# A change to a kernel

A Trainium2 kernel in Tile for eight cores. Each change is traced through the code before it is run; then its result is given, and at the end why.

## The kernel

This version passes the check below. Lines that stand in the diff are not repeated here, as marked.

~~~python
import math
from concourse import bass, mybir
from concourse.masks import make_identity
# ... lines 4 to 20 stand in the diff
        "x": (shard, None, None),
# ... lines 22 to 332 stand in the diff
~~~

## The check

Each version is built for the chip and then run in the instruction-level simulator with its race detector on. The run must end, and the outputs must be finite and agree with the reference within bounds. A version can fail by a data race, a semaphore race, a deadlock, NaN or inf, wrong values, a read of memory that it has not written, or a refusal by the build. The simulator fills memory that was never written with NaN and refuses most reads of bytes that still belong to an earlier tile. Tile gives a tile its slot at its first write; tiles of one tag take their slots in the order in which the code first writes them, while other ready work may be reordered; a deadlock over slots is found when the kernel is built.

## Change 1, to the kernel above

~~~diff
--- before.py
+++ after.py
@@ -4,17 +4,20 @@
 ACT = mybir.ActivationFunctionType
 ALU = mybir.AluOpType
 AX = mybir.AxisListType
+ENG = mybir.EngineType
 BF = mybir.dt.bfloat16
 F32 = mybir.dt.float32
 U32 = mybir.dt.uint32
-PSUM = bass.MemoryType.PSUM
 P = 128
 N = 1024
 NB = 8
+NC = 4
+CW = 256
 E = 8
 L = 5
 CORES = [list(range(8))]
 LN_EPS = 1e-5
+EXP_LN_SET = "natural_log_exp_and_others"
 def input_shard_spec():
     shard = ("core_a", "core_b", "hbm")
     return {
@@ -22,311 +25,341 @@
         "adj": (shard, None, None),
         "nodemask": (shard, None),
     }
-def rstd_of(nc, pool, var, n, neghalf, name):
-    ve = pool.tile([P, n], F32, name=name + "_ve")
-    rs = pool.tile([P, n], F32, name=name + "_rs")
-    nc.vector.tensor_scalar(ve[:], var, LN_EPS, None, op0=ALU.add)
-    nc.gpsimd.tensor_tensor(rs[:], ve[:], neghalf[:, :n], op=ALU.pow)
-    return rs
 def kernel(tc, ins, outs):
     nc = tc.nc
     out = outs[0]
     mm = nc.tensor.matmul
+    V = nc.vector
+    S = nc.scalar
+    G = nc.gpsimd
     with (
         tc.sbuf_pool(name="const", bufs=1) as const,
         tc.sbuf_pool(name="work", bufs=2) as work,
+        tc.psum_pool(name="psum", bufs=1) as psum,
     ):
+        def ps(tag, shape, dt=F32):
+            bufs = {"A": 2, "G": 4, "M": 2}[tag]
+            return psum.tile(shape, dt, name="ps" + tag, tag=tag, bufs=bufs)
+        S.preload_act_table_set(EXP_LN_SET)
         xs = const.tile([P, NB, P], BF, name="xs")
-        nc.sync.dma_start(xs[:], ins["x"][0].rearrange("(p b) d -> p b d", b=NB))
-        adj = const.tile([P, NB, N], BF, name="adj")
+        nc.sync.dma_start(xs[:], ins["x"][0].rearrange("(b p) d -> p b d", p=P))
+        wg = const.tile([P, L, P], BF, name="wg")
+        S.dma_start(wg[:], ins["L0_gnn_weight"].rearrange("l d e -> d l e"))
+        adj = [const.tile([P, 2, N], BF, name=f"adj{q}") for q in range(4)]
         adj_src = ins["adj"][0].rearrange("(b p) j -> p b j", p=P)
+        nc.sync.dma_start(adj[0][:], adj_src[:, 0:2, :])
+        nc.sync.dma_start(adj[1][:], adj_src[:, 2:4, :])
         wih = const.tile([P, 3, P], BF, name="wih")
         whh = const.tile([P, 3, P], BF, name="whh")
-        nc.scalar.dma_start(wih[:], ins["L0_gnn_w_ih"].rearrange("(g c) d -> c g d", c=P))
-        nc.scalar.dma_start(whh[:], ins["L0_gnn_w_hh"].rearrange("(g c) d -> c g d", c=P))
-        bias_rows = const.tile([6, P], BF, name="bias_rows")
-        nc.scalar.dma_start(bias_rows[0:3, :], ins["L0_gnn_b_ih"].rearrange("(g c) -> g c", c=P))
-        nc.scalar.dma_start(bias_rows[3:6, :], ins["L0_gnn_b_hh"].rearrange("(g c) -> g c", c=P))
-        wg = const.tile([P, L, P], BF, name="wg")
-        nc.scalar.dma_start(wg[:], ins["L0_gnn_weight"].rearrange("l d e -> d l e"))
-        for b in range(NB):
-            nc.sync.dma_start(adj[:, b, :], adj_src[:, b, :])
-        mask = const.tile([P, NB], BF, name="mask")
-        nc.scalar.dma_start(mask[:], ins["nodemask"][0].rearrange("(p b) -> p b", b=NB))
-        wr = const.tile([P, E], BF, name="wr")
-        nc.scalar.dma_start(wr[:], ins["L0_ffn_Wr"][:, :])
-        rows = const.tile([1, 2 * P + E], BF, name="rows")
-        nc.scalar.dma_start(rows[:, 0:P], ins["L0_ffn_gamma"][:].unsqueeze(0))
-        nc.scalar.dma_start(rows[:, P : 2 * P], ins["L0_ffn_beta"][:].unsqueeze(0))
-        nc.scalar.dma_start(rows[:, 2 * P :], ins["L0_ffn_br"][:].unsqueeze(0))
-        b1r = const.tile([E, 2, P], BF, name="b1r")
-        nc.scalar.dma_start(b1r[:], ins["L0_ffn_b1"].rearrange("e (g f) -> e g f", f=P))
-        b2r = const.tile([E, P], BF, name="b2r")
-        nc.scalar.dma_start(b2r[:], ins["L0_ffn_b2"][:, :])
+        S.dma_start(wih[:], ins["L0_gnn_w_ih"].rearrange("(g c) d -> c g d", c=P))
+        nc.sync.dma_start(adj[2][:], adj_src[:, 4:6, :])
+        S.dma_start(whh[:], ins["L0_gnn_w_hh"].rearrange("(g c) d -> c g d", c=P))
+        nc.sync.dma_start(adj[3][:], adj_src[:, 6:8, :])
         w1 = const.tile([P, E, 2 * P], BF, name="w1")
         nc.sync.dma_start(w1[:], ins["L0_ffn_W1"].rearrange("e d f -> d e f"))
         w2 = const.tile([P, E, 2, P], BF, name="w2")
         nc.sync.dma_start(w2[:], ins["L0_ffn_W2"].rearrange("e (g f) d -> f e g d", f=P))
+        maskT = const.tile([P, N], BF, name="maskT")
+        nc.sync.dma_start(maskT[:], ins["nodemask"][:, :].broadcast_to([P, N]))
         ident = const.tile([P, P], BF, name="ident")
         make_identity(nc, ident[:])
-        identf = const.tile([P, P], F32, name="identf")
-        make_identity(nc, identf[:])
+        mean_w = const.tile([P, P], BF, name="mean_w")
+        V.memset(mean_w[:], 1.0 / P)
+        eps = const.tile([P, 1], F32, name="eps")
+        V.memset(eps[:], LN_EPS)
         ones_row = const.tile([1, P], BF, name="ones_row")
-        nc.vector.memset(ones_row[:], 1.0)
-        neghalf = const.tile([P, NB], F32, name="neghalf")
-        nc.gpsimd.memset(neghalf[:], -0.5)
+        V.memset(ones_row[:], 1.0)
+        bias_rows = const.tile([6, P], BF, name="bias_rows")
+        G.dma_start(bias_rows[0:3, :], ins["L0_gnn_b_ih"].rearrange("(g c) -> g c", c=P))
+        G.dma_start(bias_rows[3:6, :], ins["L0_gnn_b_hh"].rearrange("(g c) -> g c", c=P))
+        rows = const.tile([1, 2 * P + E], BF, name="rows")
+        G.dma_start(rows[:, 0:P], ins["L0_ffn_gamma"][:].unsqueeze(0))
+        G.dma_start(rows[:, P : 2 * P], ins["L0_ffn_beta"][:].unsqueeze(0))
+        G.dma_start(rows[:, 2 * P :], ins["L0_ffn_br"][:].unsqueeze(0))
+        b1r = const.tile([E, 2, P], BF, name="b1r")
+        G.dma_start(b1r[:], ins["L0_ffn_b1"].rearrange("e (g f) -> e g f", f=P))
+        b2r = const.tile([E, P], BF, name="b2r")
+        G.dma_start(b2r[:], ins["L0_ffn_b2"][:, :])
+        wr = const.tile([P, E], BF, name="wr")
+        G.dma_start(wr[:], ins["L0_ffn_Wr"][:, :])
+        neghalf = const.tile([P, 4], F32, name="neghalf")
+        G.memset(neghalf[:], -0.5)
         econst = const.tile([P, E], F32, name="econst")
-        nc.gpsimd.memset(econst[:], math.e)
+        G.memset(econst[:], math.e)
+        ones8 = const.tile([E, P], BF, name="ones8")
+        G.memset(ones8[:], 1.0)
+        def layernorm_T(src, dst, accum=None):
+            pmean = ps("M", [P, CW])
+            mm(pmean[:], lhsT=mean_w[:], rhs=src, start=True, stop=True)
+            xc = work.tile([P, CW], BF, name="xc", bufs=3)
+            V.tensor_tensor(xc[:], src, pmean[:], op=ALU.subtract)
+            sq = work.tile([P, CW], BF, name="sq", bufs=3)
+            V.tensor_tensor(sq[:], xc[:], xc[:], op=ALU.mult)
+            pvar = ps("M", [P, CW])
+            mm(pvar[:], lhsT=mean_w[:], rhs=sq[:], start=True, stop=True)
+            ln = work.tile([P, CW], F32, name="ln", bufs=3)
+            S.activation(ln[:], pvar[:], ACT.Ln, bias=eps[:])
+            rs = work.tile([P, CW], F32, name="rs", bufs=3)
+            S.activation(rs[:], ln[:], ACT.Exp, scale=-0.5)
+            if accum is None:
+                V.tensor_tensor(dst, xc[:], rs[:], op=ALU.mult)
+            else:
+                V.scalar_tensor_tensor(dst, xc[:], 1.0, rs[:], op0=ALU.mult, op1=ALU.mult, accum_out=accum)
+        xT = [const.tile([P, CW], BF, name=f"xT{c}") for c in range(NC)]
+        hT = [work.tile([P, CW], BF, name=f"hT{c}") for c in range(NC)]
+        for c in range(NC):
+            px = ps("G", [P, 2, P], BF)
+            for k in range(2):
+                nc.tensor.transpose(px[:, k, :], xs[:, 2 * c + k, :], ident[:])
+            V.tensor_copy(xT[c][:], px[:].rearrange("p k q -> p (k q)"))
+            layernorm_T(xT[c][:], hT[c][:])
+        S.preload_act_table(ACT.Sigmoid)
         wihT = const.tile([P, 3, P], BF, name="wihT")
         whhT = const.tile([P, 3, P], BF, name="whhT")
-        bias = const.tile([P, 6], F32, name="bias")
+        for src, dst in ((wih, wihT), (whh, whhT)):
+            pt = ps("G", [P, 3, P], BF)
+            for g in range(3):
+                nc.tensor.transpose(pt[:, g, :], src[:, g, :], ident[:])
+            S.copy(dst[:], pt[:])
+        pb = ps("G", [P, 22])
+        mm(pb[:, 0:6], lhsT=bias_rows[:], rhs=ident[0:6, 0:6], start=True, stop=True)
+        for g in range(2):
+            mm(pb[:, 6 + 8 * g : 14 + 8 * g], lhsT=b1r[:, g, :], rhs=ident[0:E, 0:E], start=True, stop=True)
+        bias = const.tile([P, 22], F32, name="bias")
+        V.tensor_copy(bias[:], pb[:])
         brz = const.tile([P, 2], F32, name="brz")
-        b1T = const.tile([P, 2, E], F32, name="b1T")
-        gb = const.tile([P, 2 * P + E], F32, name="gb")
-        hT = const.tile([P, N], BF, name="hT0")
-        with tc.psum_pool(name="ps0", bufs=1) as ps0:
-            pt = ps0.tile([P, 6, P], BF, name="pt")
-            for g in range(3):
-                nc.tensor.transpose(pt[:, g, :], wih[:, g, :], ident[:])
-                nc.tensor.transpose(pt[:, 3 + g, :], whh[:, g, :], ident[:])
-            nc.vector.tensor_copy(wihT[:], pt[:, 0:3, :])
-            nc.vector.tensor_copy(whhT[:], pt[:, 3:6, :])
-            pb = ps0.tile([P, 32], F32, name="pb")
-            mm(pb[:, 0:6], lhsT=bias_rows[:], rhs=ident[0:6, 0:6], start=True, stop=True)
-            for g in range(2):
-                mm(pb[:, 8 + 8 * g : 16 + 8 * g], lhsT=b1r[:, g, :], rhs=ident[0:E, 0:E], start=True, stop=True)
-            nc.vector.tensor_copy(bias[:], pb[:, 0:6])
-            nc.vector.tensor_tensor(brz[:], bias[:, 0:2], bias[:, 3:5], op=ALU.add)
-            nc.vector.tensor_copy(b1T[:], pb[:, 8:24].rearrange("p (g e) -> p g e", e=E))
-            pg = ps0.tile([P, 2 * P + E], F32, name="pg")
-            mm(pg[:], lhsT=ones_row[:], rhs=rows[:], start=True, stop=True)
-            nc.scalar.copy(gb[:], pg[:])
-            st = work.tile([P, NB, 6], F32, name="st")
-            mv = work.tile([P, NB, 2], F32, name="mv")
-            for b in range(NB):
-                nc.vector.bn_stats(st[:, b, :], xs[:, b, :])
-                nc.vector.bn_aggr(mv[:, b, :], st[:, b, :])
-            rs = rstd_of(nc, work, mv[:, :, 1], NB, neghalf, "ln1")
-            xn = const.tile([P, NB, P], BF, name="xn")
-            for b in range(NB):
-                nc.vector.tensor_scalar(
-                    xn[:, b, :], xs[:, b, :], mv[:, b, 0:1], rs[:, b : b + 1], op0=ALU.subtract, op1=ALU.mult
+        V.tensor_tensor(brz[:], bias[:, 0:2], bias[:, 3:5], op=ALU.add)
+        b1T = bias[:, 6:22].rearrange("p (g e) -> p g e", e=E)
+        pg = ps("G", [P, 2 * P])
+        mm(pg[:], lhsT=ones_row[:], rhs=rows[:, 0 : 2 * P], start=True, stop=True)
+        gb = const.tile([P, 2 * P], BF, name="gb")
+        S.copy(gb[:], pg[:])
+        wrf = const.tile([P, E], F32, name="wrf")
+        V.tensor_scalar(wrf[:], wr[:], 1.0 / N, None, op0=ALU.mult)
+        amat = [const.tile([P, 2, N], BF, name=f"amat{q}") for q in range(4)]
+        for q in range(4):
+            V.tensor_scalar(amat[q][:], adj[q][:], 0.0, None, op0=ALU.not_equal)
+        x1T = [const.tile([P, CW], BF, name=f"x1T{c}") for c in range(NC)]
+        def message(l, c, h):
+            pm = ps("M", [P, 2, P])
+            for k in range(2):
+                mm(pm[:, k, :], lhsT=h[c][:, k * P : (k + 1) * P], rhs=wg[:, l, :], start=True, stop=True)
+            ms = work.tile([P, 2, P], BF, name=f"ms{c}")
+            if c % 2 == 0:
+                V.tensor_copy(ms[:], pm[:])
+            else:
+                S.copy(ms[:], pm[:])
+            return ms
+        def aggregate(pa, j, c, ms):
+            for k in range(2):
+                mm(
+                    pa[j][:], lhsT=ms[:, k, :], rhs=amat[c][:, k, j * 512 : (j + 1) * 512],
+                    start=(c == 0 and k == 0), stop=(c == NC - 1 and k == 1),
                 )
-            hv = hT[:].rearrange("d (p b) -> d p b", b=NB)
-            for g in range(2):
-                px = ps0.tile([P, 4, P], BF, name=f"px{g}")
-                for k in range(4):
-                    nc.tensor.transpose(px[:, k, :], xn[:, 4 * g + k, :], ident[:])
-                nc.scalar.copy(hv[:, :, 4 * g : 4 * g + 4], px[:].rearrange("d b p -> d p b"))
-        amat = const.tile([P, NB, N], BF, name="amat")
-        for b in range(NB):
-            nc.vector.tensor_scalar(amat[:, b, :], adj[:, b, :], 0.0, None, op0=ALU.not_equal)
-        with tc.psum_pool(name="psg", bufs=1) as psg:
-            for l in range(L):
-                ms = work.tile([P, NB, P], BF, name="ms")
-                for g in range(2):
-                    pm = psg.tile([P, 4, P], F32, name=f"pm{g}")
-                    for k in range(4):
-                        b = 4 * g + k
-                        mm(pm[:, k, :], lhsT=hT[:, b * P : (b + 1) * P], rhs=wg[:, l, :], start=True, stop=True)
-                    nc.vector.tensor_copy(ms[:, 4 * g : 4 * g + 4, :], pm[:])
-                pa = [psg.tile([P, 512], F32, name=f"pa{j}") for j in range(2)]
-                for g in range(2):
-                    for j in range(2):
-                        for k in range(4):
-                            b = 4 * g + k
-                            mm(
-                                pa[j][:], lhsT=ms[:, b, :], rhs=amat[:, b, j * 512 : (j + 1) * 512],
-                                start=(b == 0), stop=(b == NB - 1),
-                            )
-                hn_new = work.tile([P, N], BF, name="hT")
-                for j in range(2):
-                    js = slice(j * 512, (j + 1) * 512)
-                    ag = work.tile([P, 512], BF, name=f"ag{j}")
-                    nc.scalar.copy(ag[:], pa[j][:])
-                    pr = psg.tile([P, 512], F32, name="pr")
-                    pz = psg.tile([P, 512], F32, name="pz")
-                    pi = psg.tile([P, 512], F32, name="pi")
-                    ph = psg.tile([P, 512], F32, name="ph")
-                    mm(pr[:], lhsT=whhT[:, 0, :], rhs=hT[:, js], start=True, stop=False)
-                    mm(pz[:], lhsT=whhT[:, 1, :], rhs=hT[:, js], start=True, stop=False)
-                    mm(ph[:], lhsT=whhT[:, 2, :], rhs=hT[:, js], start=True, stop=True)
-                    mm(pr[:], lhsT=wihT[:, 0, :], rhs=ag[:], start=False, stop=True)
-                    mm(pz[:], lhsT=wihT[:, 1, :], rhs=ag[:], start=False, stop=True)
-                    mm(pi[:], lhsT=wihT[:, 2, :], rhs=ag[:], start=True, stop=True)
-                    r = work.tile([P, 512], BF, name=f"r{j}")
-                    z = work.tile([P, 512], BF, name=f"z{j}")
-                    nc.scalar.activation(r[:], pr[:], ACT.Sigmoid, bias=brz[:, 0:1])
-                    nc.scalar.activation(z[:], pz[:], ACT.Sigmoid, bias=brz[:, 1:2])
-                    t = work.tile([P, 512], BF, name=f"t{j}")
-                    nc.vector.scalar_tensor_tensor(t[:], ph[:], bias[:, 5:6], r[:], op0=ALU.add, op1=ALU.mult)
-                    t2 = work.tile([P, 512], BF, name=f"t2{j}")
-                    nc.vector.tensor_tensor(t2[:], pi[:], t[:], op=ALU.add)
-                    nn = work.tile([P, 512], BF, name=f"nn{j}")
-                    nc.scalar.activation(nn[:], t2[:], ACT.Tanh, bias=bias[:, 2:3])
-                    zh = work.tile([P, 512], BF, name=f"zh{j}")
-                    nc.gpsimd.tensor_tensor(zh[:], z[:], hT[:, js], op=ALU.mult)
-                    zc = work.tile([P, 512], BF, name=f"zc{j}")
-                    nc.vector.tensor_scalar(zc[:], z[:], -1.0, 1.0, op0=ALU.mult, op1=ALU.add)
-                    v = work.tile([P, 512], BF, name=f"v{j}")
-                    nc.vector.tensor_tensor(v[:], zc[:], nn[:], op=ALU.mult)
-                    nc.vector.tensor_tensor(hn_new[:, js], v[:], zh[:], op=ALU.add)
-                hT = hn_new
-        x1 = const.tile([P, NB, P], F32, name="x1")
-        xn2 = const.tile([P, NB, P], BF, name="xn2")
-        xn2T = const.tile([P, NB, P], BF, name="xn2T")
-        hsum = work.tile([P, 2], F32, name="hsum")
-        with tc.psum_pool(name="ps1", bufs=1) as ps1:
-            hb = hT[:].rearrange("d (p b) -> d b p", b=NB)
-            maskf = work.tile([P, NB], F32, name="maskf")
-            nc.vector.tensor_copy(maskf[:], mask[:])
-            st2 = work.tile([P, NB, 6], F32, name="st2")
-            mv2 = work.tile([P, NB, 2], F32, name="mv2")
-            for g in range(2):
-                px = ps1.tile([P, 4, P], BF, name=f"ph{g}")
-                for k in range(4):
-                    b = 4 * g + k
-                    nc.tensor.transpose(px[:, k, :], hb[:, b, :], ident[:])
-                    nc.vector.scalar_tensor_tensor(
-                        x1[:, b, :], px[:, k, :], maskf[:, b : b + 1], xs[:, b, :], op0=ALU.mult, op1=ALU.add
+        def gate_h(c, h):
+            prz = ps("G", [P, 2, CW])
+            pih = ps("G", [P, 2, CW])
+            mm(prz[:, 0, :], lhsT=whhT[:, 0, :], rhs=h[c][:], start=True, stop=False, skip_group_check=True)
+            mm(prz[:, 1, :], lhsT=whhT[:, 1, :], rhs=h[c][:], start=False, stop=False, skip_group_check=True)
+            mm(pih[:, 1, :], lhsT=whhT[:, 2, :], rhs=h[c][:], start=True, stop=True, skip_group_check=True)
+            return prz, pih
+        def gate_i(prz, pih, ag):
+            mm(prz[:, 0, :], lhsT=wihT[:, 0, :], rhs=ag, start=False, stop=False, skip_group_check=True)
+            mm(prz[:, 1, :], lhsT=wihT[:, 1, :], rhs=ag, start=False, stop=True, skip_group_check=True)
+            mm(pih[:, 0, :], lhsT=wihT[:, 2, :], rhs=ag, start=False, stop=True, skip_group_check=True)
+        def update(l, c, prz, pih, h):
+            r = work.tile([P, CW], BF, name=f"r{c}")
+            z = work.tile([P, CW], BF, name=f"z{c}")
+            S.activation(r[:], prz[:, 0, :], ACT.Sigmoid, bias=brz[:, 0:1])
+            S.activation(z[:], prz[:, 1, :], ACT.Sigmoid, bias=brz[:, 1:2])
+            t = work.tile([P, CW], BF, name=f"t{c}")
+            V.scalar_tensor_tensor(t[:], pih[:, 1, :], bias[:, 5:6], r[:], op0=ALU.add, op1=ALU.mult)
+            t2 = work.tile([P, CW], BF, name=f"t2{c}")
+            V.tensor_tensor(t2[:], pih[:, 0, :], t[:], op=ALU.add)
+            nn = work.tile([P, CW], BF, name=f"nn{c}")
+            S.activation(nn[:], t2[:], ACT.Tanh, bias=bias[:, 2:3])
+            zh = work.tile([P, CW], BF, name=f"zh{c}")
+            G.tensor_tensor(zh[:], z[:], h[c][:], op=ALU.mult)
+            zc = work.tile([P, CW], BF, name=f"zc{c}")
+            V.tensor_scalar(zc[:], z[:], -1.0, 1.0, op0=ALU.mult, op1=ALU.add)
+            if l == L - 1:
+                cs = slice(c * CW, (c + 1) * CW)
+                zcm = work.tile([P, CW], BF, name=f"zcm{c}")
+                V.tensor_tensor(zcm[:], zc[:], maskT[:, cs], op=ALU.mult)
+                zhm = work.tile([P, CW], BF, name=f"zhm{c}")
+                G.tensor_tensor(zhm[:], zh[:], maskT[:, cs], op=ALU.mult)
+                zhx = work.tile([P, CW], BF, name=f"zhx{c}")
+                G.tensor_tensor(zhx[:], zhm[:], xT[c][:], op=ALU.add)
+                zc, zh, dst = zcm, zhx, x1T[c]
+            else:
+                dst = work.tile([P, CW], BF, name=f"hT{c}")
+            v = work.tile([P, CW], BF, name=f"v{c}")
+            V.tensor_tensor(v[:], zc[:], nn[:], op=ALU.mult)
+            V.tensor_tensor(dst[:], v[:], zh[:], op=ALU.add)
+            return dst
+        for l in range(L):
+            pa = [ps("A", [P, 512]) for j in range(2)]
+            ms = [None] * NC
+            for c in range(2):
+                ms[c] = message(l, c, hT)
+                aggregate(pa, 0, c, ms[c])
+                aggregate(pa, 1, c, ms[c])
+            for c in range(2, 4):
+                ms[c] = message(l, c, hT)
+                aggregate(pa, 0, c, ms[c])
+            new = [None] * NC
+            for j in range(2):
+                cc = (2 * j, 2 * j + 1)
+                gates = [gate_h(c, hT) for c in cc]
+                ag = []
+                for i, c in enumerate(cc):
+                    a = work.tile([P, CW], BF, name=f"ag{c}")
+                    if i == 0:
+                        S.copy(a[:], pa[j][:, 0:CW])
+                    else:
+                        V.tensor_copy(a[:], pa[j][:, CW:])
+                    ag.append(a)
+                for i, c in enumerate(cc):
+                    gate_i(*gates[i], ag[i][:])
+                if j == 0:
+                    aggregate(pa, 1, 2, ms[2])
+                    aggregate(pa, 1, 3, ms[3])
+                for i, c in enumerate(cc):
+                    new[c] = update(l, c, *gates[i], hT)
+            hT = new
+        S.preload_act_table_set(EXP_LN_SET)
+        xn2T = [const.tile([P, 512], BF, name=f"xn2T{q}") for q in range(2)]
+        hsum = const.tile([P, NC], F32, name="hsum")
+        for c in range(NC):
+            layernorm_T(x1T[c][:], xn2T[c // 2][:, (c % 2) * CW : (c % 2 + 1) * CW], accum=hsum[:, c : c + 1])
+        hs = work.tile([P, 1], F32, name="hs")
+        V.tensor_reduce(hs[:], hsum[:], axis=AX.X, op=ALU.add)
+        pl = ps("M", [P, E])
+        mm(pl[:], lhsT=ones_row[:], rhs=rows[:, 2 * P :], start=True, stop=False)
+        mm(pl[:], lhsT=hs[:].broadcast_to([P, P]), rhs=wrf[:], start=False, stop=True)
+        nmx = work.tile([P, 1], F32, name="nmx")
+        V.tensor_reduce(nmx[:], pl[:], axis=AX.X, op=ALU.max, negate=True)
+        ex = work.tile([P, E], F32, name="ex")
+        sm = work.tile([P, 1], F32, name="sm")
+        S.activation(ex[:], pl[:], ACT.Exp, bias=nmx[:], accum_out=sm[:])
+        ri = work.tile([P, 1], F32, name="ri")
+        V.reciprocal(ri[:], sm[:])
+        rw = work.tile([P, E], F32, name="rw")
+        V.tensor_scalar(rw[:], ex[:], ri[:], None, op0=ALU.mult)
+        S.preload_act_table(ACT.Gelu)
+        rwall = work.tile([P, 8, E], F32, name="rwall")
+        with tc.collective(replica_groups=CORES, shared_outs=[rwall[:]], sems=1) as cc:
+            inc = cc.remote_dma_broadcast_einops(rwall[:], rw[:], remote_sem=cc.sems[0], repeat="R p f -> S p R f")
+            cc.wait_inc(cc.sems[0], inc, acquire=[rwall[:]])
+        x1b = const.tile([P, 2, 4, P], BF, name="x1b")
+        x1v = [t[:].rearrange("d (p b) -> d b p", b=4) for t in x1T]
+        for q in range(2):
+            px = ps("G", [P, 4, P], BF)
+            for b in range(4):
+                for k in range(2):
+                    nc.tensor.transpose(px[64 * k : 64 * k + 64, b, :], x1v[2 * q + k][:, b, :], ident[:])
+            V.tensor_tensor(
+                x1b[:, q], px[:], gb[:, P:].unsqueeze(1).broadcast_to([P, 4, P]), op=ALU.add
+            )
+        load = work.tile([P, E], F32, name="load")
+        V.tensor_reduce(load[:], rwall[:].rearrange("p r e -> p e r"), axis=AX.X, op=ALU.add)
+        cap = float(math.ceil(8 * N * 1.25 / E))
+        sc = work.tile([P, E], F32, name="sc")
+        V.reciprocal(sc[:], load[:])
+        V.tensor_scalar(sc[:], sc[:], cap / N, 1.0, op0=ALU.mult, op1=ALU.min)
+        ss = work.tile([P, E], F32, name="ss")
+        V.tensor_tensor(ss[:], rw[:], sc[:], op=ALU.mult)
+        top = work.tile([P, 8], F32, name="top")
+        V.max(top[:], ss[:])
+        idx = work.tile([P, 8], U32, name="idx")
+        V.max_index(idx[:], top[:], ss[:])
+        sh = work.tile([P, E], F32, name="sh")
+        V.tensor_scalar(sh[:], top[:], top[:, 0:1], None, op0=ALU.subtract)
+        ex2 = work.tile([P, E], F32, name="ex2")
+        G.tensor_tensor(ex2[:], econst[:], sh[:], op=ALU.pow)
+        sm2 = work.tile([P, 1], F32, name="sm2")
+        V.tensor_reduce(sm2[:], ex2[:], axis=AX.X, op=ALU.add)
+        ri2 = work.tile([P, 1], F32, name="ri2")
+        V.reciprocal(ri2[:], sm2[:])
+        df = work.tile([P, 1], F32, name="df")
+        V.tensor_tensor(df[:], ex2[:, 0:1], ex2[:, 1:2], op=ALU.subtract)
+        th = work.tile([P, 1], F32, name="th")
+        ri2h = work.tile([P, 1], F32, name="ri2h")
+        V.tensor_scalar(ri2h[:], ri2[:], 0.5, None, op0=ALU.mult)
+        S.activation(th[:], df[:], ACT.Tanh, scale=ri2h[:])
+        tw = work.tile([P, 2], F32, name="tw")
+        V.tensor_scalar(tw[:, 0:1], th[:], 0.5, 0.5, op0=ALU.mult, op1=ALU.add)
+        V.tensor_scalar(tw[:, 1:2], th[:], -0.5, 0.5, op0=ALU.mult, op1=ALU.add)
+        wd = work.tile([P, E], F32, name="wd")
+        wd1 = work.tile([P, E], F32, name="wd1")
+        V.tensor_scalar(wd1[:], ss[:], top[:, 0:1], tw[:, 0:1], op0=ALU.is_equal, op1=ALU.mult)
+        V.tensor_scalar(wd[:], ss[:], top[:, 1:2], tw[:, 1:2], op0=ALU.is_equal, op1=ALU.mult)
+        V.tensor_tensor(wd[:], wd[:], wd1[:], op=ALU.add)
+        wdd = work.tile([E, E], F32, name="wdd")
+        V.tensor_tensor(wdd[:], wd[0:E, :], ident[0:E, 0:E], op=ALU.mult)
+        wcol = work.tile([E, 1], F32, name="wcol")
+        V.tensor_reduce(wcol[:], wdd[:], axis=AX.X, op=ALU.add)
+        b2w = work.tile([E, P], BF, name="b2w")
+        V.tensor_scalar(b2w[:], b2r[:], wcol[:], None, op0=ALU.mult)
+        e_pe = []
+        b1s = []
+        w2s = []
+        for k in range(2):
+            e_pe.append(nc.tensor.value_load(idx[0:1, k : k + 1], min_val=0, max_val=E - 1))
+            e_dv = V.value_load(idx[0:1, k : k + 1], min_val=0, max_val=E - 1)
+            bk = work.tile([P, 2], F32, name=f"b1s{k}")
+            V.tensor_copy(bk[:].unsqueeze(2), b1T[:, :, bass.ds(e_dv, 1)])
+            b1s.append(bk)
+            wk = work.tile([P, 2, P], BF, name=f"w2s{k}")
+            V.tensor_scalar(
+                wk[:].unsqueeze(1), w2[:, bass.ds(e_dv, 1), :, :], tw[:, k : k + 1], None, op0=ALU.mult
+            )
+            w2s.append(wk)
+        every = [const.tile([P, 8, 512], BF, name=f"every{q}") for q in range(2)]
+        out_v = out.rearrange("r (q p b) d -> q p r (b d)", q=2, b=4)
+        hids = []
+        for q in range(2):
+            hid = const.tile([P, 4, 512], BF, name=f"hid{q}")
+            for k in range(2):
+                for f in range(2):
+                    pf = ps("G", [P, 512])
+                    mm(
+                        pf[:],
+                        lhsT=w1[:, bass.ds(e_pe[k], 1), f * P : (f + 1) * P].rearrange("p o f -> p (o f)"),
+                        rhs=xn2T[q][:], start=True, stop=True,
                     )
-                    nc.vector.bn_stats(st2[:, b, :], x1[:, b, :])
-                    nc.vector.bn_aggr(mv2[:, b, :], st2[:, b, :])
-            rs2 = rstd_of(nc, work, mv2[:, :, 1], NB, neghalf, "ln2")
-            for g in range(2):
-                pxt = ps1.tile([P, 4, P], BF, name=f"pxt{g}")
-                for k in range(4):
-                    b = 4 * g + k
-                    nc.vector.tensor_scalar(
-                        xn2[:, b, :], x1[:, b, :], mv2[:, b, 0:1], rs2[:, b : b + 1],
-                        op0=ALU.subtract, op1=ALU.mult,
-                    )
-                    nc.tensor.transpose(pxt[:, k, :], xn2[:, b, :], ident[:])
-                nc.scalar.activation(
-                    xn2T[:, 4 * g : 4 * g + 4, :], pxt[:], ACT.Copy, accum_out=hsum[:, g : g + 1]
+                    S.activation(hid[:, 2 * k + f, :], pf[:], ACT.Gelu, bias=b1s[k][:, f : f + 1])
+            hids.append(hid)
+        for q in range(2):
+            hv = hids[q][:].rearrange("f n (p b) -> f n b p", b=4)
+            xv = xn2T[q][:].rearrange("d (p b) -> d b p", b=4)
+            py = ps("A", [P, 4, P])
+            st = work.tile([P, 4, 6], F32, name="st")
+            mv = work.tile([P, 4, 2], F32, name="mv")
+            for b in range(4):
+                mm(py[:, b, :], lhsT=xv[:, b, :], rhs=ident[:], start=True, stop=False)
+                mm(py[:, b, :], lhsT=ones8[:], rhs=b2w[:], start=False, stop=False)
+                for n in range(4):
+                    mm(py[:, b, :], lhsT=hv[:, n, b, :], rhs=w2s[n // 2][:, n % 2, :], start=False, stop=(n == 3))
+                V.bn_stats(st[:, b, :], py[:, b, :])
+                V.bn_aggr(mv[:, b, :], st[:, b, :])
+            ve = work.tile([P, 4], F32, name="ve")
+            V.tensor_scalar(ve[:], mv[:, :, 1], LN_EPS, None, op0=ALU.add)
+            rs = work.tile([P, 4], F32, name="rs3")
+            G.tensor_tensor(rs[:], ve[:], neghalf[:], op=ALU.pow)
+            yn = work.tile([P, 4, P], BF, name="yn")
+            for b in range(4):
+                V.tensor_scalar(
+                    yn[:, b, :], py[:, b, :], mv[:, b, 0:1], rs[:, b : b + 1], op0=ALU.subtract, op1=ALU.mult
                 )
-            x1b = const.tile([P, NB, P], F32, name="x1b")
-            nc.gpsimd.tensor_tensor(
-                x1b[:], x1[:], gb[:, P : 2 * P].unsqueeze(1).broadcast_to([P, NB, P]), op=ALU.add
-            )
-            mean = work.tile([P, 1], F32, name="mean")
-            nc.vector.tensor_tensor(mean[:], hsum[:, 0:1], hsum[:, 1:2], op=ALU.add)
-            nc.vector.tensor_scalar(mean[:], mean[:], 1.0 / N, None, op0=ALU.mult)
-            wrf = work.tile([P, E], F32, name="wrf")
-            nc.vector.tensor_copy(wrf[:], wr[:])
-            pl = ps1.tile([P, E], F32, name="pl")
-            mm(pl[:], lhsT=mean[:].broadcast_to([P, P]), rhs=wrf[:], start=True, stop=True)
-            lg = work.tile([P, E], F32, name="lg")
-            nc.vector.tensor_tensor(lg[:], pl[:], gb[:, 2 * P :], op=ALU.add)
-            def softmax(src, name):
-                mx = work.tile([P, 1], F32, name=name + "mx")
-                nc.vector.tensor_reduce(mx[:], src, axis=AX.X, op=ALU.max)
-                sh = work.tile([P, E], F32, name=name + "sh")
-                nc.vector.tensor_scalar(sh[:], src, mx[:], None, op0=ALU.subtract)
-                ex = work.tile([P, E], F32, name=name + "ex")
-                nc.gpsimd.tensor_tensor(ex[:], econst[:], sh[:], op=ALU.pow)
-                sm = work.tile([P, 1], F32, name=name + "sm")
-                nc.vector.tensor_reduce(sm[:], ex[:], axis=AX.X, op=ALU.add)
-                ri = work.tile([P, 1], F32, name=name + "ri")
-                nc.vector.reciprocal(ri[:], sm[:])
-                rw = work.tile([P, E], F32, name=name + "rw")
-                nc.vector.tensor_scalar(rw[:], ex[:], ri[:], None, op0=ALU.mult)
-                return rw
-            rw = softmax(lg[:], "s1")
-            rwall = work.tile([P, 8, E], F32, name="rwall")
-            with tc.collective(replica_groups=CORES, shared_outs=[rwall[:]], sems=1) as cc:
+            yg = work.tile([P, 4, P], BF, name="yg")
+            V.tensor_tensor(yg[:], yn[:], gb[:, 0:P].unsqueeze(1).broadcast_to([P, 4, P]), op=ALU.mult)
+            fin = work.tile([P, 4, P], BF, name="fin")
+            V.tensor_tensor(fin[:], yg[:], x1b[:, q], op=ALU.add)
+            with tc.collective(replica_groups=CORES, shared_outs=[every[q][:]], sems=1) as cc:
                 inc = cc.remote_dma_broadcast_einops(
-                    rwall[:], rw[:], remote_sem=cc.sems[0], repeat="R p f -> S p R f"
+                    every[q][:], fin[:].rearrange("p b d -> p (b d)"), remote_sem=cc.sems[0],
+                    repeat="R p f -> S p R f",
                 )
-                cc.wait_inc(cc.sems[0], inc, acquire=[rwall[:]])
-            load = work.tile([P, E], F32, name="load")
-            nc.vector.tensor_reduce(load[:], rwall[:].rearrange("p r e -> p e r"), axis=AX.X, op=ALU.add)
-            cap = float(math.ceil(8 * N * 1.25 / E))
-            sc = work.tile([P, E], F32, name="sc")
-            nc.vector.reciprocal(sc[:], load[:])
-            nc.vector.tensor_scalar(sc[:], sc[:], cap / N, 1.0, op0=ALU.mult, op1=ALU.min)
-            ss = work.tile([P, E], F32, name="ss")
-            nc.vector.tensor_tensor(ss[:], rw[:], sc[:], op=ALU.mult)
-            rw2 = softmax(ss[:], "s2")
-            top = work.tile([P, 8], F32, name="top")
-            nc.vector.max(top[:], rw2[:])
-            idx = work.tile([P, 8], U32, name="idx")
-            nc.vector.max_index(idx[:], top[:], rw2[:])
-            df = work.tile([P, 1], F32, name="df")
-            nc.vector.tensor_tensor(df[:], top[:, 0:1], top[:, 1:2], op=ALU.subtract)
-            th = work.tile([P, 1], F32, name="th")
-            nc.scalar.activation(th[:], df[:], ACT.Tanh, scale=0.5)
-            tw = work.tile([P, 2], F32, name="tw")
-            nc.vector.tensor_scalar(tw[:, 0:1], th[:], 0.5, 0.5, op0=ALU.mult, op1=ALU.add)
-            nc.vector.tensor_scalar(tw[:, 1:2], th[:], -0.5, 0.5, op0=ALU.mult, op1=ALU.add)
-            wd = work.tile([P, E], F32, name="wd")
-            w1h = work.tile([P, E], F32, name="w1h")
-            nc.vector.tensor_scalar(w1h[:], rw2[:], top[:, 0:1], tw[:, 0:1], op0=ALU.is_equal, op1=ALU.mult)
-            nc.vector.tensor_scalar(wd[:], rw2[:], top[:, 1:2], tw[:, 1:2], op0=ALU.is_equal, op1=ALU.mult)
-            nc.vector.tensor_tensor(wd[:], wd[:], w1h[:], op=ALU.add)
-            wdd = work.tile([E, E], F32, name="wdd")
-            nc.vector.tensor_tensor(wdd[:], wd[0:E, :], identf[0:E, 0:E], op=ALU.mult)
-            wcol = work.tile([E, 1], F32, name="wcol")
-            nc.vector.tensor_reduce(wcol[:], wdd[:], axis=AX.X, op=ALU.add)
-            b2w = work.tile([E, P], BF, name="b2w")
-            nc.vector.tensor_scalar(b2w[:], b2r[:], wcol[:], None, op0=ALU.mult)
-            ones8 = work.tile([E, P], BF, name="ones8")
-            nc.gpsimd.memset(ones8[:], 1.0)
-        fin = const.tile([P, NB, P], BF, name="fin")
-        with tc.psum_pool(name="ps2", bufs=2) as ps2:
-            hid = []
-            w2s = []
-            for k in range(2):
-                e_pe = nc.tensor.value_load(idx[0:1, k : k + 1], min_val=0, max_val=E - 1)
-                e_dv = nc.vector.value_load(idx[0:1, k : k + 1], min_val=0, max_val=E - 1)
-                b1s = work.tile([P, 2], F32, name=f"b1s{k}")
-                nc.vector.tensor_copy(b1s[:].unsqueeze(2), b1T[:, :, bass.ds(e_dv, 1)])
-                w2k = work.tile([P, 2, P], BF, name=f"w2s{k}")
-                nc.vector.tensor_scalar(
-                    w2k[:].unsqueeze(1), w2[:, bass.ds(e_dv, 1), :, :], tw[:, k : k + 1], None, op0=ALU.mult
-                )
-                w2s.append(w2k)
-                hk = work.tile([P, 2, N], BF, name=f"hid{k}")
-                for f in range(2):
-                    for j in range(2):
-                        pf = ps2.tile([P, 512], F32, name="pf")
-                        mm(
-                            pf[:],
-                            lhsT=w1[:, bass.ds(e_pe, 1), f * P : (f + 1) * P].rearrange("p o f -> p (o f)"),
-                            rhs=xn2T[:, 4 * j : 4 * j + 4, :].rearrange("p b q -> p (b q)"),
-                            start=True, stop=True,
-                        )
-                        nc.scalar.activation(
-                            hk[:, f, j * 512 : (j + 1) * 512], pf[:], ACT.Gelu, bias=b1s[:, f : f + 1]
-                        )
-                hid.append(hk)
-            st3 = work.tile([P, NB, 6], F32, name="st3")
-            mv3 = work.tile([P, NB, 2], F32, name="mv3")
-            ys = const.tile([P, NB, P], F32, name="ys")
-            for b in range(NB):
-                py = ps2.tile([P, P], F32, name="py")
-                bs = slice(b * P, (b + 1) * P)
-                mm(py[:], lhsT=xn2T[:, b, :], rhs=ident[:], start=True, stop=False)
-                mm(py[:], lhsT=ones8[:], rhs=b2w[:], start=False, stop=False)
-                for k in range(2):
-                    for f in range(2):
-                        mm(py[:], lhsT=hid[k][:, f, bs], rhs=w2s[k][:, f, :], start=False, stop=(k == 1 and f == 1))
-                nc.scalar.copy(ys[:, b, :], py[:])
-                nc.vector.bn_stats(st3[:, b, :], ys[:, b, :])
-                nc.vector.bn_aggr(mv3[:, b, :], st3[:, b, :])
-            rs3 = rstd_of(nc, work, mv3[:, :, 1], NB, neghalf, "ln3")
-            for b in range(NB):
-                yn = work.tile([P, P], F32, name="yn")
-                nc.vector.tensor_scalar(
-                    yn[:], ys[:, b, :], mv3[:, b, 0:1], rs3[:, b : b + 1], op0=ALU.subtract, op1=ALU.mult
-                )
-                nc.vector.tensor_tensor(yn[:], yn[:], gb[:, 0:P], op=ALU.mult)
-                nc.vector.tensor_tensor(fin[:, b, :], yn[:], x1b[:, b, :], op=ALU.add)
-        every = const.tile([P, 8, NB * P], BF, name="every")
-        with tc.collective(replica_groups=CORES, shared_outs=[every[:]], sems=1) as cc:
-            inc = cc.remote_dma_broadcast_einops(
-                every[:], fin[:].rearrange("p b d -> p (b d)"), remote_sem=cc.sems[0],
-                repeat="R p f -> S p R f",
-            )
-            cc.wait_inc(cc.sems[0], inc, acquire=[every[:]])
-        nc.sync.dma_start(out.rearrange("r (p b) d -> p r (b d)", b=NB), every[:])
+                cc.wait_inc(cc.sems[0], inc, acquire=[every[q][:]])
+            nc.sync.dma_start(out_v[q], every[q][:])
~~~

### Trace

1. Hunks in diff order. Header: `NC = 4`, `CW = 256`, `EXP_LN_SET`; the local `PSUM` constant goes. Pools: one PSUM pool, tags A:2, G:4, M:2. Loads: `xs` goes from `(p b)` to `(b p)`, adj splits into four tiles, small loads move to the GpSimd queue, and a `maskT` broadcast load is new. LN1 becomes `layernorm_T` by matmul with `mean_w`. The GRU runs in four 256-column chunks, with two gates per bank. Mask and residual move into the last layer's `update`. LN2 is transposed with `accum_out`. The router starts earlier and drops one softmax. The FFN, final norm and output broadcast run in two halves `q`.

2. PSUM space. The largest tiles are `[P, 512]`, `[P, 2, CW]` and `[P, 4, P]` in F32, 2048 bytes each, one bank. `pm` and `pmean` take 1024 bytes. 2 + 4 + 2 = 8 banks, all of them. SBUF: the large items are adj 16 KiB, amat 16, `every` 16, hid 8, w1 4 and w2 4; the other tiles are a few KiB at most each, and all together stay below the roughly 208 KiB usable.

3. Do the slots deadlock? Tag G is first written by four `px`, two `pt`, `pb`, `pg`, then per layer `prz0, pih0, prz1, pih1` for j=0 and four more for j=1. The j=1 `gate_h(2)` needs the slot of `prz0`, which is released by the sigmoids of `update(0)`. Those need `gate_i`, which needs `ag`, which needs pa[0] complete; `aggregate(pa, 0, c, ...)` for c=0..3 precedes `gate_h`. Nothing here waits for j=1. The last layer's G tiles are followed by two `px`, then eight `pf`, each drained by one engine read. Tag A: pa[0], pa[1] per layer; layer 1's pa[0] needs layer 0's two `ag` copies, which precede it. Tag M: pmean0, pvar0, pmean1; pmean1 waits for the subtract of chunk 0, which frees its slot. No cycle.

4. SBUF rotation of `hT{c}` at two slots: the initial value, then layers 0 to 3. Layer 1's new hT0 takes the initial hT0's slot; its readers are layer 0's messages, gates and `zh`, all earlier. Layer 1 itself reads layer 0's slot. `ms{c}` likewise has two slots, with its aggregates inside the same layer. Layer 4 writes `x1T`, in const. No self-wait.

5. Do two gates in one bank destroy each other's sums? `prz[:, 0, :]` with `start=True` clears the bits of the whole bank; `prz[:, 1, :]` with `start=False` finds clear bits and overwrites. Both `gate_i` writes then find set bits and add. For `pih`, the start is on half 1, and half 0 arrives with `start=False` on clear bits, so it overwrites. The Trainium skill's PSUM page names exactly this idiom: the first-flag only on the first matmul issued in the bank, with disjoint columns. The starts are traced first, and their operands are ready no later than those of `gate_i`.

6. `py` opens four groups in one bank, each with `start=True`. Could b=1's start clear b=0's bits mid-group, since its `xv` operand is ready early? Between them stands `V.bn_stats(st[:, b, :], py[:, b, :])`, which reads the bank after b=0's `stop`. Same-bank accesses of two engines inside one tensor are serialised, and TensorE pairs keep queue order, so b=1 begins after group 0 is complete. The cleared bits leave data alone, so the later reads of `py[:, 0, :]` in `yn` still see it. `pm` and `pb` hold one-matmul groups, where clearing does no harm.

7. Node order. `xs` block b, partition p is node 128b+p; the transpose into `px[:, k, :]` gives xT[c] column k*128+q, node 256c+128k+q, which is natural. `amat[c][:, k]` is source block 2c+k, matching `ms[:, k]` from `h[c]` columns k*128. For c=3, k=1 that is block 7, and `stop` falls there. `pa[j][:, 0:CW]` is chunk 2j and `CW:` is chunk 2j+1, matching `cc`. Every index agrees.

8. The half-tile transposes: `px[64 * k : 64 * k + 64, b, :]` from `x1v[2q+k][:, b, :]`, `[128, 64]`. The output is 64 nodes by 128 features at partition 0 or 64, legal column positions. Row 64k+s, block b is node 512q+256k+4s+b = 512q+4(64k+s)+b. `out_v` with `(q p b)`, b=4, gives the same, and so do `xv` and `hv`. The bf16 runs are 128 elements, even and aligned; a later transpose clears bits but keeps data, and nothing accumulates.

9. Mask and residual: `zcm*nn + zh*mask + xT` equals mask*h + x. `maskT` holds nodemask along the free dimension in natural order, filled by DMA before use. The old code read `ins["nodemask"][0]` as N values; the new one broadcasts the 2-D form to `[P, N]`, right if the shard keeps one row, as index 0 suggests.

10. LayerNorm: `mean_w` is 1/128, exact in bf16, so the matmul gives the mean over features on every partition; the variance likewise. `Ln(var+eps)` then `Exp(-0.5*)` is the inverse root, and both functions lie in the named set by the skill's ScalarE page. `eps` is memset before. For var=0 the log of 1e-5 is finite. VectorE reads only one PSUM operand in each of these.

11. `accum_out` on `scalar_tensor_tensor` with `op1=ALU.mult`: does it add? The Trainium skill does not say for this instruction; the accumulator is F32 and the four columns of `hsum` are each written. Taken as a sum over 256 nodes, `hs` is the total, and `wrf` carries 1/N. `pl` opens with the bias row under `start=True`, then adds the F32 product. This stays a residual risk for F.

12. Router algebra. The old selection was on softmax(ss); ss has the same order. `sh = top - top0`, `ex2` holds all eight terms, and `sm2` is the same denominator. `th = tanh((ex2_0-ex2_1)*0.5/sm2)` equals tanh of half the old difference. `is_equal` compares ss with copies of itself, exactly. The bias diagonal uses bf16 `ident`, where 0 and 1 are exact.

13. Expert operands: `b1T` is a view of `bias[:, 6:22]` as (g e), and `pb` columns 6+8g hold b1 group g, consistent. `hid[:, 2k+f]` pairs with `w2s[n // 2][:, n % 2]`: n=3 gives k=1, f=1. GpSimd operands (`zh`, `zhm`, `zhx`, `ex2`, `rs3`) are all SBUF, none PSUM.

14. Collectives. Each half has its own `every[q]` and its own scope with `sems=1`; `fin` has two slots for two halves, so no source is reused. `acquire=[every[q][:]]` precedes the output DMA. The first collective keeps its former form. No semaphore is shared between halves in the printed lines.

15. Precision: `x1T`, `yn`, `yg`, `fin` and `xc` are now bf16 where some were F32. Each rounding is about 0.4 percent at most, and the former `fin` was already bf16. An expert flip would need near ties in `ss`; averaging over 1024 nodes damps the rounding.

16. Weighing: no certain fault was met. The riskiest new access is the shared bank of `prz` and `pih`, closed by `mm(prz[:, 1, :], ..., start=False` after the single start. What remains is the meaning of `accum_out` and rounding (F), then a builder refusal (H). The forecast is that the version passes.

Verdict before the run: it passes the check (chance of passing: 80 in 100).

### Result

The version passed the check.

## Why change 1 passed

A near version read memory that it had not written, or went out of bounds:

~~~text
concourse.bass_interp.WorkerFailure: Worker process crashed during simulation: 1 (exit code 1), 2 (exit code 1), 3 (exit code 1), 4 (exit code 1), 5 (exit code 1), 6 (exit code 1), 7 (exit code 1), 8 (exit code 1)
Worker 1 raised RuntimeError: Attempt to read data for psum tensor psG_245 (id: 15) accessed memory that's potentially conflicting with
- psG_198 (line 42, id: 7)
(The other workers' errors are in this exception's `raised`, and on stderr.)
~~~

From that version to this one:

~~~diff
--- before.py
+++ after.py
@@ -122,13 +122,13 @@
                 nc.tensor.transpose(pt[:, g, :], src[:, g, :], ident[:])
             S.copy(dst[:], pt[:])
-        pb = ps("G", [P, 24])
+        pb = ps("G", [P, 22])
         mm(pb[:, 0:6], lhsT=bias_rows[:], rhs=ident[0:6, 0:6], start=True, stop=True)
         for g in range(2):
-            mm(pb[:, 8 + 8 * g : 16 + 8 * g], lhsT=b1r[:, g, :], rhs=ident[0:E, 0:E], start=True, stop=True)
-        bias = const.tile([P, 24], F32, name="bias")
+            mm(pb[:, 6 + 8 * g : 14 + 8 * g], lhsT=b1r[:, g, :], rhs=ident[0:E, 0:E], start=True, stop=True)
+        bias = const.tile([P, 22], F32, name="bias")
         V.tensor_copy(bias[:], pb[:])
         brz = const.tile([P, 2], F32, name="brz")
         V.tensor_tensor(brz[:], bias[:, 0:2], bias[:, 3:5], op=ALU.add)
-        b1T = bias[:, 8:24].rearrange("p (g e) -> p g e", e=E)
+        b1T = bias[:, 6:22].rearrange("p (g e) -> p g e", e=E)
         pg = ps("G", [P, 2 * P])
         mm(pg[:], lhsT=ones_row[:], rhs=rows[:, 0 : 2 * P], start=True, stop=True)
~~~

The place that could break most easily is `V.tensor_copy(bias[:], pb[:])`, which reads the whole of `pb`. Here `pb` is `[P, 22]`: the bias matmul writes columns 0 to 5, and `mm(pb[:, 6 + 8 * g : 14 + 8 * g], ...)` writes 6 to 13 and 14 to 21. That is 6 + 8 + 8 = 22 columns, so every column read has been written. `b1T = bias[:, 6:22]` follows the same offsets.

The near version made `pb` `[P, 24]` and wrote 0 to 5, 8 to 15 and 16 to 23. Columns 6 and 7 had no writer, yet the copy read all 24. Tag G has four slots and `pb` is its seventh tile (four `px`, two `pt`, then `pb`), so in order of use it likely takes the third `px`'s slot. The message says the read of `psG_245` met bytes of `psG_198`. Its line 42 is the shared `return psum.tile(...)` of `ps`, so it does not tell the uses of tag G apart. But `pb` is the only PSUM tile that the differing lines change, and the refusal goes when its gap goes, so `psG_245` is `pb`; the earlier tile is likely that `px`.

The deciding rule, that most reads of bytes that still belong to an earlier tile are refused, this copy's among them, is the simulator's, as the message shows. In the near version nothing uses `bias[:, 6:8]` afterwards, so harm on a chip is unlikely (not run).

The trace in hindsight. The forecast was right, but no step tested whether every column that `V.tensor_copy(bias[:], pb[:])` reads had a writer. Step 13 came closest, with "`pb` columns 6+8g hold b1 group g", and stopped short of the count 6 + 8 + 8 = 22.

Step 1 is false in "drops one softmax": `ex2`, `sm2` and `ri2` still form the second softmax's exponentials, sum and reciprocal, and what goes is its separate max reduction and its normalised vector, as step 12 itself shows. The other recounted numbers hold.

Step 9 rested on an unseen `nodemask` shape, and step 11 guessed that `accum_out` sums over the columns. The pass settles both for the check, along with step 15's rounding on these inputs.

To carry over. When a PSUM tile packs several matmul outputs and one copy evacuates the whole tile, add up the written columns against the copied ones; a padding gap in a reused slot is a read of the earlier tile's bytes where that tile wrote them.
